# A change to a kernel

A Trainium2 kernel in raw Bass. Each change is traced through the code before it is run; then its result is given, and at the end why.

## The inputs

From the reference program:

~~~python
kernel_name = 'mk_perceiver_d1_seqx_r4_b4b042'
~~~

The reference program's inputs, by name, type and shape:

~~~text
x: float32 [4, 256, 256]
ctx_768: float32 [4, 4096, 192]
L0_xattn_Wq: float32 [256, 256]
L0_xattn_bq: float32 [256]
L0_xattn_Wk: float32 [192, 256]
L0_xattn_bk: float32 [256]
L0_xattn_Wv: float32 [192, 256]
L0_xattn_bv: float32 [256]
L0_xattn_Wo: float32 [256, 256]
L0_xattn_bo: float32 [256]
L0_attn_Wq: float32 [256, 256]
L0_attn_Wk: float32 [256, 256]
L0_attn_Wv: float32 [256, 256]
L0_attn_Wo: float32 [256, 256]
L0_ffn_W1: float32 [8, 256, 1024]
L0_ffn_b1: float32 [8, 1024]
L0_ffn_W2: float32 [8, 1024, 256]
L0_ffn_b2: float32 [8, 256]
L0_ffn_Wr: float32 [256, 8]
L0_ffn_br: float32 [8]
~~~

## The kernel

This version passes the check below. Parts that the changes do not touch are left out, as marked.

~~~python
from contextlib import ExitStack
import numpy as np
import concourse.bass as bass
from concourse import mybir
F32 = mybir.dt.float32
BF16 = mybir.dt.bfloat16
ALU = mybir.AluOpType
ACT = mybir.ActivationFunctionType
AX = mybir.AxisListType
P = 128
B, T, D = 4, 256, 256
S, DC = 4096, 192
H = 16
DH = D // H
NH = B * H
TOK = B * T
NT = TOK // P
FC = D // P
E, HID = 8, 1024
HC = HID // P
KB = 512
NBLK = B * S // KB
NC = S // P
VW = DH + 1
PARTS = 6 * DH
K_PART = (0, 0, 0, 1, 1, 2)
Q_PART = (0, 1, 2, 0, 1, 0)
SCALE = DH ** -0.5
CLAMP = 10000.0
EPS = 1e-5
LOW = 64.0
FLOOR = float(np.exp(-LOW))
def layer_norm_steps(dve, nc, sem, base, x, stats, mv, ve, first=None):
    for t in range(NT):
        last = dve.bn_stats(stats[:, t, :], x[:, t, :])
    last.then_inc(sem, 1)
    dve.wait_ge(sem, base + 1)
    for t in range(NT):
        last = dve.bn_aggr(mv[:, t, :], stats[:, t, :])
    last.then_inc(sem, 1)
    dve.wait_ge(sem, base + 2)
    dve.tensor_scalar(ve[:], mv[:, :, 1], EPS, None, ALU.add).then_inc(sem, 1)
def build_program(nc, a, out):
    with ExitStack() as life:
        def dram(name, shape, dt):
            return nc.dram_tensor(name, shape, dt).ap()
        def sem(name):
            return life.enter_context(nc.semaphore(name))
        psum = life.enter_context(nc.psum_tensor("psum", [P, 8, 512], F32))
        x_sb = life.enter_context(nc.sbuf_tensor("x_sb", [P, NT, D], F32))
        ident = life.enter_context(nc.sbuf_tensor("ident", [P, P], F32))
        identb = life.enter_context(nc.sbuf_tensor("identb", [P, P], BF16))
        ones_row = life.enter_context(nc.sbuf_tensor("ones_row", [1, P], F32))
# ... lines 54 to 58 left out
        o_all = life.enter_context(nc.sbuf_tensor("o_all", [P, FC, NH * DH], F32))
        xn = life.enter_context(nc.sbuf_tensor("xn", [P, NT, D], F32))
        xnT = life.enter_context(nc.sbuf_tensor("xnT", [P, FC, TOK], F32))
        k_parts = dram("k_parts", (3, NH, DH, S), BF16)
        q_parts = dram("q_parts", (3, NH, DH, T), BF16)
        v_heads = dram("v_heads", (B, H, P, NC, VW), F32)
        qk_rot = dram("qk_rot", (2, H, DH, TOK), F32)
        project_queries(nc, a, psum, x_sb, ident, identb, ones_row, neg_half, stats, mv, ve, rstd, xn, xnT, q_parts)
        project_context(nc, a, psum, k_parts, v_heads)
        cross_attention(nc, a, psum, identb, k_parts, q_parts, v_heads, o_all)
# ... lines 69 to 72 left out
def norm_and_turn(nc, which, psum, x, ident, neg_half, stats, mv, ve, rstd, xn, xnT, ready, done_sem, sem):
    s_stat, s_rstd, s_xn, s_turn = (sem(which + n) for n in ("_stat", "_rstd", "_xn", "_turn"))
    def dve(v):
# ... lines 76 to 78 left out
        for t in range(NT):
            v.tensor_scalar(xn[:, t, :], x[:, t, :], mv[:, t, 0:1], rstd[:, t:t + 1], ALU.subtract,
# ... lines 81 to 87 left out
    def pe(t_):
        for n in range(4):
            for k in range(4):
                t = 4 * (n % 2) + k
                t_.wait_ge(s_xn, t + 1)
                mm = t_.transpose(psum[:, n, k * P:k * P + P], xn[:, t, (n // 2) * P:(n // 2) * P + P], ident[:])
            mm.then_inc(s_turn, 1)
    return dve, pool, pe
def project_queries(nc, a, psum, x_sb, ident, identb, ones_row, neg_half, stats, mv, ve, rstd, xn, xnT, q_parts):
    with ExitStack() as life:
        def sb(name, shape, dt):
            return life.enter_context(nc.sbuf_tensor(name, shape, dt))
        def sem(name):
            return life.enter_context(nc.semaphore(name))
# ... lines 102 to 104 left out
        rest = sb("rest", [P, 4, 512], F32)
        parts = sb("parts", [P, 3, 4, 512], BF16)
        s_load, s_const, s_turned, s_q, s_full = (sem(n) for n in ("pq_load", "pq_const", "pq_turned", "pq_q", "pq_full"))
        s_hi, s_rest, s_mid, s_low, s_store = (sem(n) for n in ("pq_hi", "pq_rest", "pq_mid", "pq_low", "pq_store"))
        block = life.enter_context(nc.Block())
        norm_dve, norm_pool, norm_pe = norm_and_turn(
            nc, "ln1", psum, x_sb, ident, neg_half, stats, mv, ve, rstd, xn, xnT,
            lambda v: v.wait_ge(s_load, 16 * 4), s_turned, sem)
        @block.sync
        def _(sp):
            sp.dma_start(x_sb[:], a["x"].rearrange("(t p) d -> p t d", p=P)).then_inc(s_load, 16)
            sp.dma_start(ident[:], a["ident"]).then_inc(s_load, 16)
            sp.dma_start(wq[:], a["xq_w"].rearrange("(c p) n -> p c n", p=P)).then_inc(s_load, 16)
            sp.dma_start(bq[:], a["xq_b"]).then_inc(s_load, 16)
            sp.wait_ge(s_hi, 4)
            sp.wait_ge(s_low, 8)
            for part in range(3):
                for c in range(FC):
                    dst = q_parts[part].rearrange("(b c h) d t -> c (h d) b t", b=B, c=FC)[c]
                    src = parts[:, part, 2 * c:2 * c + 2, :].rearrange("p m (b t) -> p (m b) t", b=2)
# ... lines 125 to 127 left out
        def _(g):
# ... lines 129 to 133 left out
        def _(pe):
            norm_pe(pe)
            pe.wait_ge(s_turned, 4)
            for n in range(4):
                for c in range(FC):
                    mm = pe.matmul(psum[:, 4 + n, :], wq[:, c, (n // 2) * P:(n // 2) * P + P],
                                   xnT[:, c, (n % 2) * 512:(n % 2) * 512 + 512], start=(c == 0), stop=(c == FC - 1))
                mm.then_inc(s_q, 1)
        @block.scalar
        def _(act):
            for n in range(4):
                act.wait_ge(s_full, n + 1)
                act.copy(parts[:, 0, n, :], q_full[:, n, :]).then_inc(s_hi, 1)
            for n in range(4):
                act.wait_ge(s_rest, n + 1)
                act.copy(parts[:, 1, n, :], rest[:, n, :]).then_inc(s_mid, 1)
        @block.vector
        def _(v):
            norm_dve(v)
            v.tensor_copy(identb[:], ident[:])
# ... lines 154 to 157 left out
            for n in range(4):
                v.wait_ge(s_hi, n + 1)
                v.tensor_tensor(rest[:, n, :], q_full[:, n, :], parts[:, 0, n, :], ALU.subtract).then_inc(s_rest, 1)
            for n in range(4):
                v.wait_ge(s_mid, n + 1)
                v.tensor_tensor(parts[:, 2, n, :], rest[:, n, :], parts[:, 1, n, :], ALU.subtract).then_inc(s_low, 2)
def project_context(nc, a, psum, k_parts, v_heads):
    with ExitStack() as life:
        def sb(name, shape, dt):
            return life.enter_context(nc.sbuf_tensor(name, shape, dt))
        def sem(name):
            return life.enter_context(nc.semaphore(name))
# ... lines 170 to 174 left out
        parts = sb("kparts", [P, 2, 3, FC, KB], BF16)
        rest = sb("krest", [P, 2, FC, KB], F32)
        vals = sb("vals", [P, 2, H, 4, VW], F32)
        s_w, s_ones = sem("pc_w"), sem("pc_ones")
        s_ctx = [sem(f"pc_ctx{p}") for p in range(2)]
        s_k, s_v, s_hi, s_rest, s_mid, s_low, s_vals = (
            sem(n) for n in ("pc_k", "pc_v", "pc_hi", "pc_rest", "pc_mid", "pc_low", "pc_vals"))
        s_store = [sem(f"pc_store{p}") for p in range(2)]
        block = life.enter_context(nc.Block())
        def load(sp, n, p):
            sp.dma_start(ctx_a[:, p, :], a["ctxT"][n // 8, 0:P, bass.ds((n % 8) * KB, KB)]).then_inc(s_ctx[p], 16)
            sp.dma_start(ctx_b[0:R2, p, :], a["ctxT"][n // 8, P:DC, bass.ds((n % 8) * KB, KB)]).then_inc(s_ctx[p], 16)
        def store(sp, n, p):
# ... lines 188 to 190 left out
            kd = k_parts.rearrange("s (b c h) d t -> b (h d) s c t", b=B, c=FC)
            for c in range(FC):
                sp.dma_start(kd[n // 8, :, :, c, bass.ds((n % 8) * KB, KB)], parts[:, p, :, c, :]).then_inc(s_store[p], 16)
            sp.wait_ge(s_vals, 2 * (n + 1))
            vd = v_heads.rearrange("b h p c w -> b p h (c w)")
            sp.dma_start(vd[n // 8, :, :, bass.ds((n % 8) * 4 * VW, 4 * VW)],
                         vals[:, p].rearrange("p h c w -> p h (c w)")).then_inc(s_store[p], 16)
        @block.sync
        def _(sp):
# ... lines 200 to 205 left out
            for n in range(2):
                load(sp, n, n)
            with sp.Fori(0, NBLK // 2 - 1) as i:
                for p in range(2):
                    n = 2 * i + p
                    sp.wait_ge(s_v, 2 * (n + 1))
                    load(sp, n + 2, p)
# ... lines 213 to 218 left out
        def _(g):
# ... lines 220 to 223 left out
        def _(pe):
            pe.wait_ge(s_w, 16 * 6)
            pe.wait_ge(s_ones, 2)
            def work(i, p, first):
# ... lines 228 to 233 left out
                    pe.matmul(psum[:, 2 * p + c, :], w_b[:, 0, c * P:c * P + P], ctx_b[:, p, :], start=False,
                              stop=True).then_inc(s_k, 1)
                for m in range(2):
                    if not first:
                        pe.wait_ge(s_vals, 2 * (n - 2) + m + 1)
                    for k in range(2):
                        rows = slice((2 * m + k) * P, (2 * m + k) * P + P)
                        bank = psum[:, 4 + 2 * p + m, k * D:k * D + D]
                        pe.matmul(bank, ctx_a[:, p, rows], w_a[:, 1, :], start=True, stop=False)
                        mm = pe.matmul(bank, ctx_b[:, p, rows], w_b[:, 1, :], start=False, stop=True)
                    mm.then_inc(s_v, 1)
            for p in range(2):
                work(0, p, True)
            with pe.Fori(1, NBLK // 2) as i:
                for p in range(2):
                    work(i, p, False)
        @block.scalar
        def _(act):
            act.wait_ge(s_ones, 2)
            def work(i, p, first):
                n = 2 * i + p
                if not first:
                    act.wait_ge(s_store[p], 48 * i)
                for c in range(FC):
                    act.wait_ge(s_k, 2 * n + c + 1)
                    act.copy(parts[:, p, 0, c, :], psum[:, 2 * p + c, :]).then_inc(s_hi, 1)
                for m in range(2):
                    act.wait_ge(s_v, 2 * n + m + 1)
                    act.copy(vals[:, p, :, 2 * m:2 * m + 2, 0:DH],
                             psum[:, 4 + 2 * p + m, :].rearrange("p (c h d) -> p h c d", c=2, h=H)).then_inc(s_vals, 1)
                for c in range(FC):
                    act.wait_ge(s_rest, 2 * n + c + 1)
                    act.copy(parts[:, p, 1, c, :], rest[:, p, c, :]).then_inc(s_mid, 1)
            for p in range(2):
                work(0, p, True)
            with act.Fori(1, NBLK // 2) as i:
                for p in range(2):
                    work(i, p, False)
        @block.vector
        def _(v):
            def work(i, p, first):
                n = 2 * i + p
                for c in range(FC):
                    v.wait_ge(s_hi, 2 * n + c + 1)
                    if not first:
                        v.wait_ge(s_mid, 2 * (n - 2) + c + 1)
                        v.wait_ge(s_low, 2 * (n - 2) + c + 1)
                    v.tensor_tensor(rest[:, p, c, :], psum[:, 2 * p + c, :], parts[:, p, 0, c, :],
                                    ALU.subtract).then_inc(s_rest, 1)
                for c in range(FC):
                    v.wait_ge(s_mid, 2 * n + c + 1)
                    v.tensor_tensor(parts[:, p, 2, c, :], rest[:, p, c, :], parts[:, p, 1, c, :],
                                    ALU.subtract).then_inc(s_low, 1)
            for p in range(2):
                work(0, p, True)
            with v.Fori(1, NBLK // 2) as i:
# ... lines 290 to 511 stand in the diff
            return life.enter_context(nc.sbuf_tensor(name, shape, dt))
        def sem(name):
            return life.enter_context(nc.semaphore(name))
        w = sb(which + "_wo", [P, FC, D], F32)
        b = sb(which + "_bo", [1, D], F32)
        s_load, s_turn, s_oT, s_y, s_x = (sem(which + n) for n in ("_load", "_turn", "_oT", "_y", "_x"))
        loads = 1 if b_dram is None else 2
        block = life.enter_context(nc.Block())
        @block.sync
        def _(sp):
            sp.dma_start(w[:], w_dram.rearrange("(c p) n -> p c n", p=P)).then_inc(s_load, 16)
            if b_dram is not None:
                sp.dma_start(b[:], b_dram).then_inc(s_load, 16)
        @block.tensor
        def _(pe):
            pe.wait_ge(s_load, 16 * loads)
            for n in range(4):
                for k in range(4):
                    t = 4 * (n % 2) + k
                    src = o_all[:, t % 2, (t // 2) * D + (n // 2) * P:(t // 2) * D + (n // 2) * P + P]
                    mm = pe.transpose(psum[:, n, k * P:k * P + P], src, ident[:])
                mm.then_inc(s_turn, 1)
            pe.wait_ge(s_oT, 4)
            for t in range(NT):
                bank = psum[:, 4 + t // 2, (t % 2) * D:(t % 2) * D + D]
                for c in range(FC):
                    mm = pe.matmul(bank, oT[:, c, t * P:t * P + P], w[:, c, :], start=(c == 0),
                                   stop=(b_dram is None and c == FC - 1))
                if b_dram is not None:
                    mm = pe.matmul(bank, ones_row[:], b[:], start=False, stop=True)
                if t % 2:
                    mm.then_inc(s_y, 1)
        @block.vector
        def _(v):
            for n in range(4):
                v.wait_ge(s_turn, n + 1)
                v.tensor_copy(oT[:, n // 2, (n % 2) * 512:(n % 2) * 512 + 512], psum[:, n, :]).then_inc(s_oT, 1)
            for m in range(NT // 2):
                v.wait_ge(s_y, m + 1)
                v.tensor_tensor(x_sb[:, 2 * m:2 * m + 2, :], x_sb[:, 2 * m:2 * m + 2, :],
                                psum[:, 4 + m, :].rearrange("p (t d) -> p t d", t=2), ALU.add).then_inc(s_x, 1)
def self_attention(nc, a, psum, x_sb, ident, neg_half, stats, mv, ve, rstd, xn, xnT, qk_rot, o_all):
    with ExitStack() as outer:
        v_all = outer.enter_context(nc.sbuf_tensor("v_all", [P, NT, D], F32))
        with ExitStack() as life:
            def sb(name, shape, dt):
                return life.enter_context(nc.sbuf_tensor(name, shape, dt))
            def sem(name):
                return life.enter_context(nc.semaphore(name))
            w = sb("w_qkv", [P, 5, FC, D], F32)
            cos = sb("cos", [P, 512], F32)
            sin = sb("sin", [P, 512], F32)
            direct = sb("direct", [P, 8, 512], F32)
            swapped = sb("swapped", [P, 8, 512], F32)
            s_load, s_turned, s_mm, s_read, s_add, s_vmm, s_v, s_store = (
                sem(n) for n in ("sp_load", "sp_turned", "sp_mm", "sp_read", "sp_add", "sp_vmm", "sp_v", "sp_store"))
            block = life.enter_context(nc.Block())
            norm_dve, norm_pool, norm_pe = norm_and_turn(
                nc, "ln2", psum, x_sb, ident, neg_half, stats, mv, ve, rstd, xn, xnT, lambda v: None, s_turned, sem)
            @block.sync
            def _(sp):
                for n, name in enumerate(("sq_w", "sk_w", "sq_sw", "sk_sw", "sv_w")):
                    sp.dma_start(w[:, n], a[name].rearrange("(c p) n -> p c n", p=P)).then_inc(s_load, 16)
                sp.dma_start(cos[:], a["cos"]).then_inc(s_load, 16)
                sp.dma_start(sin[:], a["sin"]).then_inc(s_load, 16)
# ... lines 577 to 583 left out
            def _(g):
                norm_pool(g)
            @block.tensor
            def _(pe):
                norm_pe(pe)
                pe.wait_ge(s_turned, 4)
                pe.wait_ge(s_load, 16 * 7)
                for n in range(8):
# ... lines 592 to 594 left out
                    for sw in range(2):
                        for c in range(FC):
                            mm = pe.matmul(psum[:, 2 * (n % 4) + sw, :], w[:, 2 * sw + kind, c, fo * P:fo * P + P],
                                           xnT[:, c, half * 512:half * 512 + 512], start=(c == 0), stop=(c == FC - 1))
                    mm.then_inc(s_mm, 1)
                for t in range(NT):
                    if t % 2 == 0:
                        pe.wait_ge(s_read, 2 * (4 + t // 2) + 2)
                    for c in range(FC):
                        mm = pe.matmul(psum[:, t, 0:D], xnT[:, c, t * P:t * P + P], w[:, 4, c, :], start=(c == 0),
                                       stop=(c == FC - 1))
                    mm.then_inc(s_vmm, 1)
            @block.scalar
            def _(act):
                for t in range(NT):
                    act.wait_ge(s_vmm, t + 1)
                    act.copy(v_all[:, t, :], psum[:, t, 0:D]).then_inc(s_v, 1)
            @block.vector
            def _(v):
                norm_dve(v)
                v.wait_ge(s_load, 16 * 7)
# ... lines 616 to 621 left out
        with ExitStack() as life:
            def sb(name, shape, dt):
                return life.enter_context(nc.sbuf_tensor(name, shape, dt))
            def sem(name):
                return life.enter_context(nc.semaphore(name))
            qk = [sb(f"qk{s}", [DH, 2, T], F32) for s in range(4)]
            vh = [sb(f"vh{s}", [P, 2, DH], F32) for s in range(4)]
            mask = sb("mask", [P, 2 * T], F32)
            masked = sb("masked", [P, 2, 2 * T], F32)
            probs = sb("sprobs", [P, 2, 2, T], F32)
            probsT = sb("probsT", [P, 2, 3, P], F32)
            neg_m = sb("sneg_m", [P, 2, 2], F32)
# ... lines 634 to 636 left out
            s_raw = sem("sa_raw")
            s_mask = sem("sa_mask")
            s_load = [sem(f"sa_load{s}") for s in range(4)]
            s = {n: sem("sa_" + n) for n in ("s", "masked", "max", "exp", "turn", "pT", "o", "o_div", "o_read")}
            block = life.enter_context(nc.Block())
            @block.sync
            def _(sp):
                sp.dma_start(mask[:], a["mask"]).then_inc(s_mask, 16)
                def load(h, slot):
                    for k in range(2):
                        sp.dma_start(qk[slot][:, k, :], qk_rot[k, h % H, :, bass.ds((h // H) * T, T)]
                                     ).then_inc(s_load[slot], 16)
                    src = v_all[:, bass.ds((h // H) * 2, 2), bass.ds((h % H) * DH, DH)]
                    sp.dma_start(vh[slot][:], src).then_inc(s_load[slot], 16)
                for h in range(4):
                    load(h, h)
                with sp.Fori(1, NH // 4) as i:
                    for r in range(4):
                        sp.wait_ge(s["o"], 4 * i + r - 3)
                        load(4 * i + r, r)
            def periods(engine, step):
                for h in range(4):
                    step(0, h)
                with engine.Fori(1, NH // 4) as i:
                    for r in range(4):
                        step(i, r)
                for r in range(2):
                    step(NH // 4, r)
            def on(i, r, lag):
                h = 4 * i + r - lag
                return h, not isinstance(i, int) or 0 <= h < NH, not isinstance(i, int)
            @block.tensor
            def _(pe):
                def step(i, r):
                    h, live, loop = on(i, r, 0)
                    if live:
                        pe.wait_ge(s_load[r], 48 * (i + 1))
                        if loop or h >= 2:
                            pe.wait_ge(s["masked"], h - 1)
                        for qc in range(2):
                            mm = pe.matmul(psum[:, r % 2, qc * T:qc * T + T], qk[r][:, 0, qc * P:qc * P + P],
                                           qk[r][:, 1, :], start=True, stop=True)
                        mm.then_inc(s["s"], 1)
                    h, live, loop = on(i, r, 1)
                    if live:
                        par = (r - 1) % 2
                        pe.wait_ge(s["exp"], h + 1)
                        if loop or h >= 2:
                            pe.wait_ge(s["pT"], h - 1)
                        for k, (qc, kc) in enumerate(((0, 0), (1, 0), (1, 1))):
                            mm = pe.transpose(psum[:, 2 + par, k * P:k * P + P], probs[:, par, qc, kc * P:kc * P + P],
                                              ident[:])
                        mm.then_inc(s["turn"], 1)
                    h, live, loop = on(i, r, 2)
                    if live:
                        par, slot = r % 2, (r - 2) % 4
                        pe.wait_ge(s["pT"], h + 1)
                        if loop or h >= 2:
                            pe.wait_ge(s["o_read"], h - 1)
                        bank = psum[:, 4 + par, :]
                        pe.matmul(bank[:, 0:DH], probsT[:, par, 0, :], vh[slot][:, 0, :], start=True, stop=True)
                        pe.matmul(bank[:, DH:2 * DH], probsT[:, par, 1, :], vh[slot][:, 0, :], start=True, stop=False)
                        pe.matmul(bank[:, DH:2 * DH], probsT[:, par, 2, :], vh[slot][:, 1, :], start=False,
                                  stop=True).then_inc(s["o"], 1)
                periods(pe, step)
            @block.scalar
            def _(act):
                def step(i, r):
                    h, live, loop = on(i, r, 0)
                    if live:
                        act.wait_ge(s["max"], h + 1)
                        if loop or h >= 2:
                            act.wait_ge(s["turn"], h - 1)
                            act.wait_ge(s["o_div"], h - 1)
                        for qc in range(2):
                            last = act.activation(probs[:, r % 2, qc, :], masked[:, r % 2, qc * T:qc * T + T], ACT.Exp,
                                                  bias=neg_m[:, r % 2, qc:qc + 1], scale=SCALE,
                                                  accum_out=total[:, r % 2, qc:qc + 1])
                        last.then_inc(s["exp"], 1)
                    h, live, loop = on(i, r, 1)
                    if live:
                        par = (r - 1) % 2
# ... lines 719 to 721 left out
                        act.copy(probsT[:, par].rearrange("p k q -> p (k q)"), psum[:, 2 + par, 0:3 * P]).then_inc(s["pT"], 1)
                periods(act, step)
            @block.vector
            def _(v):
                v.wait_ge(s_mask, 16)
                def step(i, r):
                    h, live, loop = on(i, r, 0)
                    if live:
                        v.wait_ge(s["s"], h + 1)
                        if loop or h >= 2:
                            v.wait_ge(s["exp"], h - 1)
                        v.tensor_tensor(masked[:, r % 2, :], psum[:, r % 2, :], mask[:], ALU.min).then_inc(s["masked"], 1)
                        v.wait_ge(s["masked"], h + 1)
                        v.tensor_reduce(total_max[:, r % 2, :], masked[:, r % 2, :].rearrange("p (q k) -> p q k", q=2),
                                        AX.X, ALU.max).then_inc(s_raw, 1)
                        v.wait_ge(s_raw, h + 1)
                        v.tensor_scalar(neg_m[:, r % 2, :], total_max[:, r % 2, :], -SCALE, None,
                                        ALU.mult).then_inc(s["max"], 1)
                    h, live, loop = on(i, r, 2)
                    if live:
                        par = r % 2
                        v.wait_ge(s["o"], h + 1)
                        if loop or h >= 1:
                            v.wait_ge(s["o_read"], h)
                        v.reciprocal(recip[:], total[:, par, :]).then_inc(s["o_div"], 1)
                        v.wait_ge(s["o_div"], h + 1)
                        o = psum[:, 4 + par, 0:2 * DH].rearrange("p (q d) -> p q d", q=2)
                        v.tensor_tensor(o_all[:, :, bass.ds(h * DH, DH)], o,
                                        recip[:].unsqueeze(2).broadcast_to([P, 2, DH]), ALU.mult).then_inc(s["o_read"], 1)
                periods(v, step)
def experts(nc, a, psum, x_sb, ident, ones_row, neg_half, stats, mv, ve, rstd, xn, xnT, out):
    with ExitStack() as life:
        def sb(name, shape, dt):
            return life.enter_context(nc.sbuf_tensor(name, shape, dt))
        def sem(name):
            return life.enter_context(nc.semaphore(name))
# ... lines 758 to 775 left out
        s_b1, s_acc0b, s_gc = sem("ex_b1"), sem("ex_rec"), sem("ex_gate")
        s_load, s_turned, s_log, s_g, s_gexp, s_gT, s_gTc, s_b2, s_acc0 = (
            sem(n) for n in ("ex_load", "ex_turned", "ex_log", "ex_g", "ex_gexp", "ex_gT", "ex_gTc", "ex_b2", "ex_acc0"))
        s_w = [sem(f"ex_w{p}") for p in range(2)]
        s_up, s_gelu, s_down, s_acc, s_out = (sem(n) for n in ("ex_up", "ex_gelu", "ex_down", "ex_acc", "ex_out"))
        block = life.enter_context(nc.Block())
        norm_dve, norm_pool, norm_pe = norm_and_turn(
            nc, "ln3", psum, x_sb, ident, neg_half, stats, mv, ve, rstd, xn, xnT, lambda v: None, s_turned, sem)
        def load(sp, e, p):
            sp.dma_start(w1[p][:], a["e1_w"][e].rearrange("(c p) n -> p c n", p=P)).then_inc(s_w[p], 16)
            sp.dma_start(w2[p][:], a["e2_w"][e].rearrange("(c p) n -> p c n", p=P)).then_inc(s_w[p], 16)
        @block.sync
        def _(sp):
            sp.dma_start(wr[:], a["r_w"].rearrange("(c p) n -> p c n", p=P)).then_inc(s_load, 16)
            sp.dma_start(br[:], a["r_b"]).then_inc(s_load, 16)
            sp.dma_start(b1[:], a["e1_b"]).then_inc(s_load, 16)
            sp.dma_start(b2[:], a["e2_b"]).then_inc(s_load, 16)
# ... lines 793 to 802 left out
        def _(g):
            norm_pool(g)
        @block.tensor
        def _(pe):
            norm_pe(pe)
            pe.wait_ge(s_turned, 4)
            pe.wait_ge(s_load, 64)
            for t in range(NT):
# ... lines 811 to 813 left out
                mm = pe.matmul(bank, ones_row[:], br[:], start=False, stop=True)
            mm.then_inc(s_log, 1)
            pe.wait_ge(s_g, 7)
            for t in range(NT):
                mm = pe.transpose(psum[0:E, 5 + t // 4, (t % 4) * P:(t % 4) * P + P], gates[:, t, :], ident[:])
            mm.then_inc(s_gT, 1)
            pe.wait_ge(s_gTc, 1)
            for t in range(NT):
                mm = pe.matmul(psum[:, t // 2, (t % 2) * D:(t % 2) * D + D], gatesT[:, t * P:t * P + P], b2[:],
                               start=True, stop=True)
            mm.then_inc(s_b2, 1)
            pe.wait_ge(s_acc0, 1)
            def expert(i, p, first):
                e = 2 * i + p
                pe.wait_ge(s_w[p], 32 * (i + 1))
                for n in range(2 * HC):
# ... lines 830 to 833 left out
                    for c in range(FC):
                        mm = pe.matmul(psum[:, n % 4, :], w1[p][:, c, (n // 2) * P:(n // 2) * P + P],
                                       xnT[:, c, (n % 2) * 512:(n % 2) * 512 + 512], start=(c == 0), stop=(c == FC - 1))
                    mm.then_inc(s_up, 1)
                pe.wait_ge(s_gelu, 2 * HC * (e + 1))
                for t in range(NT):
                    if t >= 4 or not first:
                        pe.wait_ge(s_acc, NT * e + t - 3)
                    for c in range(HC):
                        mm = pe.matmul(psum[:, 4 + t % 4, 0:D], hid[:, c, t * P:t * P + P], w2[p][:, c, :],
                                       start=(c == 0), stop=(c == HC - 1))
                    mm.then_inc(s_down, 1)
# ... lines 846 to 851 left out
        def _(act):
            act.wait_ge(s_g, 4)
            act.activation(gate[:], shifted[:], ACT.Exp).then_inc(s_gexp, 1)
# ... lines 855 to 862 left out
            def bias(i, p, first):
                if not first:
                    act.wait_ge(s_gelu, 2 * HC * (2 * i + p))
                act.copy(b1_cur[:, p, :], b1[:, 2 * i + p, :]).then_inc(s_b1, 1)
# ... lines 867 to 876 left out
        def _(v):
# ... lines 878 to 917 left out
def constants():
# ... lines 919 to 924 left out
    for qc in range(2):
        mask[:, qc][np.arange(T)[None, :] > (qc * P + np.arange(P))[:, None]] = -big
    pick = np.zeros((P, VW), np.float32)
# ... lines 928 to 959 left out
~~~

## The check

Each version is built for the chip and then run in the instruction-level simulator with its race detector on. The run must end, and the outputs must be finite and agree with the reference within bounds. A version can fail by a data race, a semaphore race, a deadlock, NaN or inf, wrong values, a read of memory that it has not written, or a refusal by the build. The simulator fills memory that was never written with NaN and refuses most reads of bytes that still belong to an earlier tile.

## Change 1, to the kernel above

~~~diff
--- before.py
+++ after.py
@@ -290,222 +290,263 @@
                 for p in range(2):
                     work(i, p, False)
 def cross_attention(nc, a, psum, identb, k_parts, q_parts, v_heads, o_all):
-    SLOTS = 4
+    BUFS = 4
     with ExitStack() as life:
         def sb(name, shape, dt):
             return life.enter_context(nc.sbuf_tensor(name, shape, dt))
         def sem(name):
             return life.enter_context(nc.semaphore(name))
-        k_st = [sb(f"k_st{s}", [PARTS + 3, S], BF16) for s in range(SLOTS)]
-        q_st = [sb(f"q_st{s}", [PARTS + 3, T], BF16) for s in range(SLOTS)]
-        v_st = [sb(f"v_st{s}", [P, NC * VW], F32) for s in range(SLOTS)]
+        ROWS = PARTS + 4
+        k_st = [sb(f"k_st{n}", [ROWS, S], BF16) for n in range(BUFS)]
+        q_st = [sb(f"q_st{n}", [ROWS, T], BF16) for n in range(BUFS)]
+        v_st = [sb(f"v_st{n}", [P, NC * VW], F32) for n in range(BUFS)]
         probs = sb("probs", [P, 2, NC * T], F32)
-        mx = sb("mx", [P, 2, 16], F32)
-        neg_m = sb("neg_m", [P, 2, 2, 2], F32)
-        m_rest = sb("m_rest", [P, 2, 2, 2], F32)
-        m_parts = sb("m_parts", [P, 2, 2, 3], BF16)
+        mx = sb("mx", [P, 2, 8], F32)
+        raw_m = sb("raw_m", [P, 2], F32)
+        neg_m = sb("neg_m", [P, 2], F32)
+        m_rest = sb("m_rest", [P, 2], F32)
+        m_parts = sb("m_parts", [P, 2, 4], BF16)
+        flag = sb("flag", [P, 2], mybir.dt.int32)
         pv_sb = sb("pv_sb", [P, T], F32)
         pick = sb("pick", [P, VW], F32)
         recip = sb("recip", [P, 2], F32)
-        s_load = [sem(f"xa_load{s}") for s in range(SLOTS)]
-        names = ("const", "pick", "m_ready", "m_read", "chain", "parts", "turned", "row", "s_ready", "exp", "clamp",
-                 "pv", "pv_read", "o", "o_read", "o_div")
+        spare = sb("spare", [P, 1], F32)
+        s_kq = [sem(f"xa_kq{n}") for n in range(BUFS)]
+        s_vl = [sem(f"xa_vl{n}") for n in range(BUFS)]
+        names = ("const", "pick", "m_ready", "m_read", "raw", "neg", "high", "rest", "mid", "parts", "turned", "row",
+                 "flag", "s_ready", "exp", "clamp", "fixed", "parts0", "pv", "pv_read", "o", "o_div", "o_read")
         s = {n: sem("xa_" + n) for n in names}
-        NLOAD = 13
-        S_BANK, M_BANK, PV_BANK, MISC = 0, 3, 5, 7
+        S_BANK, M_BANK, PV_BANK, MISC = 0, 2, 6, 7
         block = life.enter_context(nc.Block())
-        def heads(engine, period):
-            for r in range(3):
+        def wait(engine, semaphore, value):
+            if not isinstance(value, int) or value > 0:
+                engine.wait_ge(semaphore, value)
+        def head(i, r):
+            h = BUFS * i + r
+            return h if not isinstance(h, int) or 0 <= h < NH else None
+        def periods(engine, slot):
+            def period(i, r):
+                for jj in range(8):
+                    slot(i, r, jj)
+            for r in range(-1, 3):
                 period(0, r)
-            with engine.Fori(0, NH // SLOTS - 1) as i:
-                for r in range(3, 3 + SLOTS):
+            with engine.Fori(0, NH // BUFS - 1) as i:
+                for r in range(3, 3 + BUFS):
                     period(i, r)
-            for r in range(3, 5):
-                period(NH // SLOTS - 1, r)
-        def flags(i, r):
-            h = 4 * i + r
-            fixed = isinstance(i, int)
-            return h, not fixed or h > 0, not fixed or h < NH, not fixed or h < NH - 1, fixed
+            for r in range(3, 6):
+                period(NH // BUFS - 1, r)
+        def stages(i, r, jj):
+            return (i, r + 1, jj), (i, r - (jj < 2), (jj - 2) % 8), (i, r - 1 - (jj < 4), (jj - 4) % 8)
         @block.sync
         def _(sp):
             sp.dma_start(pick[:], a["pick"]).then_inc(s["pick"], 16)
-            def load(h, slot):
+            def load(i, b):
+                h = BUFS * i + b
+                wait(sp, s["s_ready"], 16 * (h - BUFS + 1))
                 for g in range(6):
                     rows = slice(g * DH, g * DH + DH)
-                    sp.dma_start(k_st[slot][rows, :], k_parts[K_PART[g], h]).then_inc(s_load[slot], 16)
-                    sp.dma_start(q_st[slot][rows, :], q_parts[Q_PART[g], h]).then_inc(s_load[slot], 16)
-                sp.dma_start(v_st[slot][:], v_heads.rearrange("b h p c w -> (b h) p (c w)")[h]).then_inc(s_load[slot], 16)
-            for h in range(SLOTS):
-                load(h, h)
-            with sp.Fori(1, NH // SLOTS) as i:
-                for r in range(SLOTS):
-                    h = SLOTS * i + r
-                    sp.wait_ge(s["pv"], h - SLOTS + 1)
-                    load(h, r)
+                    sp.dma_start(k_st[b][rows, :], k_parts[K_PART[g], h]).then_inc(s_kq[b], 16)
+                    sp.dma_start(q_st[b][rows, :], q_parts[Q_PART[g], h]).then_inc(s_kq[b], 16)
+                wait(sp, s["pv"], 8 * (h - BUFS + 1))
+                sp.dma_start(v_st[b][:], v_heads.rearrange("b h p c w -> (b h) p (c w)")[h]).then_inc(s_vl[b], 16)
+            for b in range(BUFS):
+                load(0, b)
+            with sp.Fori(1, NH // BUFS) as i:
+                for b in range(BUFS):
+                    load(i, b)
         @block.gpsimd
         def _(g):
-            for k in k_st:
-                g.memset(k[PARTS:PARTS + 3, :], 1.0).then_inc(s["const"], 1)
+            for n in range(BUFS):
+                g.memset(k_st[n][PARTS:ROWS, :], 1.0).then_inc(s["const"], 1)
+                g.wait_ge(s["const"], 2 * n + 1)
+                g.memset(k_st[n][PARTS:PARTS + 1, :], 0.0).then_inc(s["const"], 1)
         @block.tensor
         def _(pe):
-            def values(h, r, jj):
-                par, slot = r % 2, r % SLOTS
+            def maxima(i, r, jj):
+                h, b = head(i, r), r % BUFS
+                if h is None:
+                    return
                 if jj == 0:
-                    if not isinstance(h, int) or h >= 2:
-                        pe.wait_ge(s["pv_read"], h - 1)
-                    else:
-                        pe.wait_ge(s["const"], SLOTS + 1)
-                pe.wait_ge(s["clamp"], 8 * h + jj + 1)
+                    pe.wait_ge(s_kq[b], 16 * 12 * (i + r // BUFS + 1))
+                wait(pe, s["m_read"], 8 * h + jj - 1)
+                qc, kb = jj // 4, 2 * (jj % 4)
+                for k in range(2):
+                    mm = pe.matmul(psum[:, M_BANK + 2 * (jj % 2) + k, :], q_st[b][0:PARTS, qc * P:qc * P + P],
+                                   k_st[b][0:PARTS, (kb + k) * 512:(kb + k + 1) * 512], start=True, stop=True)
+                mm.then_inc(s["m_ready"], 1)
+            def scores(i, r, jj):
+                h, b = head(i, r), r % BUFS
+                if h is None:
+                    return
+                if jj == 0:
+                    pe.wait_ge(s["row"], h + 1)
+                    pe.wait_ge(s["const"], 2 * BUFS)
+                for j in (2 * jj, 2 * jj + 1):
+                    wait(pe, s["exp"], 16 * h + j - 1)
+                    for k in range(2):
+                        c = 2 * j + k
+                        mm = pe.matmul(psum[:, S_BANK + j % 2, k * T:k * T + T], k_st[b][:, c * P:c * P + P],
+                                       q_st[b][:, :], start=True, stop=True)
+                    mm.then_inc(s["s_ready"], 1)
+            def values(i, r, jj):
+                h, b = head(i, r), r % BUFS
+                if h is None:
+                    return
+                if jj == 0:
+                    pe.wait_ge(s["clamp"], h + 1)
+                    pe.wait_ge(s_vl[b], 16 * (i + r // BUFS + 1))
+                    pe.wait_ge(s["fixed"], 1)
+                    wait(pe, s["pv_read"], h)
                 for g in range(4):
                     c = 4 * jj + g
-                    mm = pe.matmul(psum[32 * g:32 * g + VW, PV_BANK + par, 0:T], v_st[slot][:, c * VW:c * VW + VW],
-                                   probs[:, par, c * T:c * T + T], start=(jj == 0), stop=(jj == 7))
-                if jj == 7:
-                    mm.then_inc(s["pv"], 1)
-            def maxima(h, r, i, j):
-                slot = r % SLOTS
-                if j == 0:
-                    pe.wait_ge(s_load[slot], 16 * NLOAD * (i + r // SLOTS + 1))
-                if j >= 2 or not isinstance(h, int) or h > 0:
-                    pe.wait_ge(s["m_read"], 16 * h + j - 1)
-                qc, kb = j // 8, j % 8
-                pe.matmul(psum[:, M_BANK + j % 2, :], q_st[slot][0:PARTS, qc * P:qc * P + P],
-                          k_st[slot][0:PARTS, kb * 512:kb * 512 + 512], start=True, stop=True).then_inc(s["m_ready"], 1)
-            def turn_maxima(h, r):
+                    mm = pe.matmul(psum[32 * g:32 * g + VW, PV_BANK, 0:T], v_st[b][:, c * VW:c * VW + VW],
+                                   probs[:, r % 2, c * T:c * T + T], start=(jj == 0), stop=(jj == 7))
+                mm.then_inc(s["pv"], 1)
+            def turn_maxima(i, r):
+                h = head(i, r)
+                if h is None:
+                    return
                 pe.wait_ge(s["parts"], h + 1)
-                if not isinstance(h, int) or h >= 2:
-                    pe.wait_ge(s["o_read"], h - 1)
+                wait(pe, s["o_read"], h - 2)
                 for qc in range(2):
-                    mm = pe.matmul(psum[96:99, MISC, qc * P:qc * P + P], m_parts[:, r % 2, qc, :], identb[:],
+                    mm = pe.matmul(psum[96:100, MISC, qc * P:qc * P + P], m_parts[:, qc, :], identb[:],
                                    start=True, stop=True)
                 mm.then_inc(s["turned"], 1)
-            def scores(h, r, j):
-                slot = r % SLOTS
-                if j == 0:
-                    pe.wait_ge(s["row"], h + 1)
-                    pe.wait_ge(s["const"], SLOTS)
-                if j >= 3:
-                    pe.wait_ge(s["exp"], 16 * h + j - 2)
-                elif not isinstance(h, int) or h > 0:
-                    pe.wait_ge(s["exp"], 16 * h - (0, 2, 1)[j])
-                for k in range(2):
-                    c = 2 * j + k
-                    mm = pe.matmul(psum[:, S_BANK + j % 3, k * T:k * T + T], k_st[slot][:, c * P:c * P + P],
-                                   q_st[slot][:, :], start=True, stop=True)
-                mm.then_inc(s["s_ready"], 1)
-            def output(h):
+            def output(i, r):
+                h = head(i, r)
+                if h is None:
+                    return
                 pe.wait_ge(s["pv_read"], h + 1)
-                if not isinstance(h, int) or h >= 1:
-                    pe.wait_ge(s["o_read"], h)
+                wait(pe, s["o_read"], h)
+                if isinstance(h, int) and h > NH - 3:
+                    pe.wait_ge(s["flag"], NH)
+                else:
+                    pe.wait_ge(s["row"], h + 3)
+                    pe.wait_ge(s["flag"], h + 3)
                 for qc in range(2):
                     mm = pe.matmul(psum[:, MISC, 256 + qc * VW:256 + qc * VW + VW], pv_sb[:, qc * P:qc * P + P],
                                    pick[:], start=True, stop=True)
                 mm.then_inc(s["o"], 1)
-            def period(i, r):
-                h, before, now, after, fixed = flags(i, r)
-                if before:
-                    values(h - 1, r - 1, 0)
-                    values(h - 1, r - 1, 1)
-                if now:
-                    turn_maxima(h, r)
-                if before:
-                    values(h - 1, r - 1, 2)
-                    values(h - 1, r - 1, 3)
-                for jj in range(8):
-                    if now:
-                        scores(h, r, 2 * jj)
-                        scores(h, r, 2 * jj + 1)
-                    if after:
-                        maxima(h + 1, r + 1, i, 2 * jj)
-                        maxima(h + 1, r + 1, i, 2 * jj + 1)
-                    if before and jj < 4:
-                        values(h - 1, r - 1, 4 + jj)
-                    if before and jj == 6:
-                        output(h - 1)
+            def slot(i, r, jj):
+                of_max, of_scores, of_values = stages(i, r, jj)
+                maxima(*of_max)
+                if jj == 1:
+                    turn_maxima(i, r)
+                if jj == 5:
+                    output(i, r - 2)
+                scores(*of_scores)
+                values(*of_values)
             pe.wait_ge(s["pick"], 16)
-            for j in range(16):
-                maxima(0, 0, 0, j)
-            heads(pe, period)
+            periods(pe, slot)
         @block.scalar
         def _(act):
-            def period(i, r):
-                h, before, now, after, fixed = flags(i, r)
-                if now:
+            def exps(i, r, jj):
+                h = head(i, r)
+                if h is None:
+                    return
+                for j in (2 * jj, 2 * jj + 1):
+                    act.wait_ge(s["s_ready"], 16 * h + j + 1)
+                    if j % 2 == 0:
+                        wait(act, s["pv"], 8 * (h - 2) + jj + 1)
+                    act.activation(probs[:, r % 2, j * 512:j * 512 + 512], psum[:, S_BANK + j % 2, :],
+                                   ACT.Exp).then_inc(s["exp"], 1)
+            def slot(i, r, jj):
+                _, of_scores, _ = stages(i, r, jj)
+                exps(*of_scores)
+                h = head(i, r)
+                if jj == 1 and h is not None:
                     act.wait_ge(s["turned"], h + 1)
-                    act.copy(q_st[r % SLOTS][96:99, :], psum[96:99, MISC, 0:T]).then_inc(s["row"], 1)
-                for j in range(16):
-                    if now:
-                        act.wait_ge(s["s_ready"], 16 * h + j + 1)
-                        if j == 0 and (not fixed or h >= 2):
-                            act.wait_ge(s["pv"], h - 1)
-                        act.activation(probs[:, r % 2, j * 512:j * 512 + 512], psum[:, S_BANK + j % 3, :],
-                                       ACT.Exp).then_inc(s["exp"], 1)
-                    if before and j == 10:
-                        act.wait_ge(s["pv"], h)
-                        if not fixed or h >= 2:
-                            act.wait_ge(s["o"], h - 1)
-                        act.copy(pv_sb[:], psum[:, PV_BANK + (r - 1) % 2, 0:T]).then_inc(s["pv_read"], 1)
-            heads(act, period)
+                    wait(act, s["s_ready"], 16 * (h - 3))
+                    act.copy(q_st[r % BUFS][PARTS:PARTS + 4, :], psum[96:100, MISC, 0:T]).then_inc(s["row"], 1)
+                h = head(i, r - 2)
+                if jj == 4 and h is not None:
+                    act.wait_ge(s["pv"], 8 * (h + 1))
+                    wait(act, s["o"], h)
+                    act.copy(pv_sb[:], psum[:, PV_BANK, 0:T]).then_inc(s["pv_read"], 1)
+            periods(act, slot)
         @block.vector
         def _(v):
-            v.memset(psum[:, PV_BANK:PV_BANK + 2, 0:T], 0.0).then_inc(s["const"], 1)
-            def row_max(h, r, j):
-                v.wait_ge(s["m_ready"], 16 * h + j + 1)
-                v.tensor_reduce(mx[:, r % 2, j:j + 1], psum[:, M_BANK + j % 2, :], AX.X, ALU.max).then_inc(s["m_read"], 1)
-            def clamp(h, r, jj):
-                v.wait_ge(s["exp"], 16 * h + 2 * jj + 2)
-                p = probs[:, r % 2, jj * 1024:jj * 1024 + 1024]
-                v.tensor_scalar(p, p, 1.0, FLOOR, ALU.min, ALU.max).then_inc(s["clamp"], 1)
-            def chain(h, r, step):
-                par = r % 2
+            v.memset(psum[:, PV_BANK, 0:T], 0.0).then_inc(s["fixed"], 1)
+            flag_reg = life.enter_context(v.register("clip_flag"))
+            def row_max(i, r, jj):
+                h = head(i, r)
+                if h is None:
+                    return
+                v.wait_ge(s["m_ready"], 8 * h + jj + 1)
+                v.tensor_reduce(mx[:, r % 2, jj:jj + 1], psum[:, M_BANK + 2 * (jj % 2):M_BANK + 2 * (jj % 2) + 2, :],
+                                AX.XY, ALU.max).then_inc(s["m_read"], 1)
+            def chain(i, r, step):
+                h = head(i, r)
+                if h is None:
+                    return
+                inside, hi, mid, low = (m_parts[:, :, k] for k in range(4))
                 if step == 0:
-                    v.wait_ge(s["m_read"], 16 * h + 16)
+                    v.wait_ge(s["m_read"], 8 * h + 8)
+                    v.tensor_reduce(raw_m[:], mx[:, r % 2, :].rearrange("p (q k) -> p q k", q=2), AX.X, ALU.max,
+                                    negate=True).then_inc(s["raw"], 1)
+                elif step == 1:
+                    v.wait_ge(s["raw"], h + 1)
+                    wait(v, s["turned"], h)
+                    v.tensor_scalar(neg_m[:], raw_m[:], CLAMP - LOW, -CLAMP, ALU.min, ALU.max).then_inc(s["neg"], 1)
+                    v.tensor_scalar(hi, raw_m[:], CLAMP - LOW, -CLAMP, ALU.min, ALU.max).then_inc(s["high"], 1)
+                elif step == 2:
+                    v.wait_ge(s["neg"], h + 1)
+                    v.wait_ge(s["high"], h + 1)
+                    v.tensor_tensor(m_rest[:], neg_m[:], hi, ALU.subtract).then_inc(s["rest"], 1)
+                    v.tensor_tensor(inside, raw_m[:], neg_m[:], ALU.not_equal).then_inc(s["parts0"], 1)
+                elif step == 3:
+                    v.wait_ge(s["rest"], h + 1)
+                    v.tensor_copy(mid, m_rest[:]).then_inc(s["mid"], 1)
                 else:
-                    v.wait_ge(s["chain"], 5 * h + step)
-                raw, neg, rest = neg_m[:, par, 0], neg_m[:, par, 1], m_rest[:, par, 0]
-                hi, mid, low = (m_parts[:, par, :, k] for k in range(3))
-                if step == 0:
-                    v.tensor_reduce(raw, mx[:, par, :].rearrange("p (q k) -> p q k", q=2), AX.X, ALU.max,
-                                    negate=True).then_inc(s["chain"], 1)
-                elif step == 1:
-                    v.tensor_scalar(neg, raw, CLAMP - LOW, -CLAMP, ALU.min, ALU.max).then_inc(s["chain"], 1)
-                elif step == 2:
-                    v.tensor_copy(hi, neg).then_inc(s["chain"], 1)
-                elif step == 3:
-                    v.tensor_tensor(rest, neg, hi, ALU.subtract).then_inc(s["chain"], 1)
-                elif step == 4:
-                    v.tensor_copy(mid, rest).then_inc(s["chain"], 1)
-                else:
-                    v.tensor_tensor(low, rest, mid, ALU.subtract).then_inc(s["parts"], 1)
-            def finish(h):
+                    v.wait_ge(s["mid"], h + 1)
+                    v.wait_ge(s["parts0"], h + 1)
+                    v.tensor_tensor(low, m_rest[:], mid, ALU.subtract).then_inc(s["parts"], 1)
+            def read_flag(i, r):
+                h = head(i, r)
+                if h is None:
+                    return
+                v.wait_ge(s["turned"], h + 1)
+                v.tensor_reduce(flag[96:97, r % 2:r % 2 + 1], psum[96:97, MISC, 0:T], AX.X, ALU.max).then_inc(s["flag"], 1)
+            def clamp(i, r):
+                h = head(i, r)
+                if h is None:
+                    return
+                v.wait_ge(s["exp"], 16 * (h + 1))
+                v.wait_ge(s["flag"], h + 1)
+                v.memset(spare[:], 0.0)
+                v.reg_load(flag_reg, flag[96:97, r % 2:r % 2 + 1])
+                with v.If_ne(flag_reg, 0):
+                    p = probs[:, r % 2, :]
+                    v.tensor_scalar(p, p, 1.0, FLOOR, ALU.min, ALU.max).then_inc(s["clamp"], 1)
+                with v.Else():
+                    v.memset(spare[:], 0.0).then_inc(s["clamp"], 1)
+            def finish(i, r):
+                h = head(i, r)
+                if h is None:
+                    return
                 v.wait_ge(s["o"], h + 1)
+                wait(v, s["o_read"], h)
                 o = psum[:, MISC, 256:256 + 2 * VW].rearrange("p (q w) -> p q w", q=2)
                 v.reciprocal(recip[:], o[:, :, DH]).then_inc(s["o_div"], 1)
                 v.wait_ge(s["o_div"], h + 1)
                 v.tensor_tensor(o_all[:, :, bass.ds(h * DH, DH)], o[:, :, 0:DH],
                                 recip[:].unsqueeze(2).broadcast_to([P, 2, DH]), ALU.mult).then_inc(s["o_read"], 1)
-            def period(i, r):
-                h, before, now, after, fixed = flags(i, r)
-                for jj in range(8):
-                    if after:
-                        row_max(h + 1, r + 1, 2 * jj)
-                        row_max(h + 1, r + 1, 2 * jj + 1)
-                    if after and jj == 7:
-                        chain(h + 1, r + 1, 0)
-                    if now and jj > 0:
-                        clamp(h, r, jj - 1)
-                if after:
-                    for step in range(1, 6):
-                        chain(h + 1, r + 1, step)
-                if now:
-                    clamp(h, r, 7)
-                if before:
-                    finish(h - 1)
-            for j in range(16):
-                row_max(0, 0, j)
-            for step in range(6):
-                chain(0, 0, step)
-            heads(v, period)
+            def slot(i, r, jj):
+                of_max, _, _ = stages(i, r, jj)
+                if jj == 0:
+                    chain(i, r, 0)
+                    chain(i, r, 1)
+                row_max(*of_max)
+                if jj == 0:
+                    chain(i, r, 2)
+                    chain(i, r, 3)
+                    chain(i, r, 4)
+                if jj == 2:
+                    read_flag(i, r)
+                    clamp(i, r - 1)
+                if jj == 6:
+                    finish(i, r - 2)
+            periods(v, slot)
 def attention_output(nc, which, w_dram, b_dram, psum, x_sb, ident, ones_row, o_all, oT):
     with ExitStack() as life:
         def sb(name, shape, dt):
~~~

### Trace

1. Hunks in diff order.
 - `SLOTS`→`BUFS` (still 4). `k_st` and `q_st` grow from 99 to 100 partitions; bytes per partition are unchanged.
 - `mx`, `neg_m` and `m_rest` shrink. New tiles: `raw_m`, `flag` (int32), `spare`. `m_parts` becomes `[P,2,4]`.
 - `s_load` splits into `s_kq` and `s_vl`. New semaphores are added, among them `raw`, `neg`, `high`, `rest`, `mid`, `parts0`, `flag` and `fixed`.
 - Banks: S 0-1, M 2-5, PV 6 (one bank), MISC 7.
 - Schedule: `periods`/`stages`, r from -1 to 2, a loop with r 3..6, then r 3..5 at i=15.
 - Sync: K/Q loads gated by `s_ready`, V loads by `pv`.
 - Pool: ones, then a zero row 96.
 - PE, ACT and DVE stages are rewritten. The clamp becomes conditional on a register.

2. Schedule bounds. Does each head run once per stage? The preamble gives h=-1..2. The loop `Fori(0, 15)` with r=3..6 gives 3..62, and the tail gives 63, 64, 65. Maxima run on r+1: heads 0..63, then None. Scores at r=64, jj 0-1 finish head 63. Values of 63 take period 64 jj 4-7 and period 65 jj 0-3; then come the PV copy at jj 4, `output` at jj 5 and `finish` at jj 6. All heads are covered.

3. Loads. `wait(sp, s["s_ready"], 16 * (h - BUFS + 1))` for h=4 is 16, all scores of head 0, and head 0's maxima were issued before them on the PE. `maxima` waits `16 * 12 * (i + r // BUFS + 1)`: for h=4 reached as i=0, r=4 that is 384, two full loads. V waits `pv` 8·(h-3), all eight increments of head h-4. Load h+1 sits behind V of h, which needs values(h-4) from period h-2 jj 3. Maxima(h+1) come in period h, so no cycle forms.

4. Constant rows. Is the Pool count safe? With n=1 the wait is 3, and only three increments have been issued by then, so all are done. PE waits for 8. K rows are 0,1,1,1 against Q rows flag, hi, mid, low, so the flag contributes 0·flag and the three parts add. The order matches `inside, hi, mid, low`. Both operands have 100 partitions, starting at 0.

5. Maxima. For jj=2, h=0 the wait is `m_read` 1, the read of banks 2-3 from jj=0. For h=5, jj=0 it is 39, the read of index 38, same bank pair. `row_max` reduces `[P,2,512]` over XY into one column. `chain` step 0 waits 8h+8 and reads eight columns. Closed.

6. Chain hazards. Vector needs a wait or an explicit drain for a read-after-write on itself; the Trainium skill's VectorE page measures stale reads between two consecutive DVE ops with no semaphore. Step 1 waits `raw`; step 2 waits `neg` and `high`; step 3 waits `rest`; step 4 waits `mid` and `parts0`. `m_parts` is single-buffered: the first write to it (`hi`) follows `wait(v, s["turned"], h)`, so PE's read of head h-1 is complete. `raw_m` is rewritten only after its readers `neg`, `high` and `parts0` were waited for. `m_rest`'s last reader carries `parts`, covered through `turned`.

7. Scores and probabilities. Scores j waits `exp` 16h+j-1, which frees bank j%2. `exps` waits `pv` 8(h-2)+jj+1, exactly the slice jj·1024 that values(h-2,jj) read. For h=2, jj=0 that is 1. Values wait `clamp` h+1, which DVE raises after `exp` 16(h+1) in either branch. Exactly one increment fires per head. Closed.

8. PV bank. Values(h,0) runs at PE period h+1 jj 4 and waits `pv_read` h. ACT copies h-1 at the same jj after exps(h+1,2), whose scores PE issues before `values`. `output(h-2)` was in period h, so the `o` wait is met. No deadlock. Partitions 17..31 of each quadrant are zeroed by the memset under `fixed`, so `pv_sb` holds no NaN.

9. MISC bank. Turn(h) writes 96:100, columns 0..255, after `o_read` h-2, meaning heads up to h-3, which are all earlier outputs. `output(h-2)` waits `row` and `flag` at h+1; the tail uses `flag` 64, with `row` 64 already met by scores(63,0). Turn(1) after read_flag(0): DVE issues read_flag(0) before chain(1), and `parts` comes from the later instruction on that strict FIFO queue.

10. Question: ACT's row copy and DVE's `read_flag` both wait `turned` h+1 and both read bank 7 on partition 96. Nothing orders them. The Trainium skill's PSUM page counts read against read in one bank × quadrant as a collision. Whether the check's race detector flags two reads is not shown; as data they are both reads, and values do not change. This stays open as a possible B.

11. Conditional clamp. `flag` is written by a max of 0/1 values into int32; `reg_load` follows `wait_ge(s["flag"], h + 1)` and a memset. Column r%2 is rewritten two heads later, after the branch has consumed the register. `spare` is written by consecutive memsets without a wait. Both write zeros from one FIFO engine and nothing reads them; a strict detector could object. The Trainium skill does not say whether a register load accepts partition 96.

12. Values when unclipped: raw equals neg, so scores minus the maximum are at most about 0, and dropped flooring is at e^-64. When clipped, the whole head is clamped as before. Numerically equivalent. PSUM operands of `not_equal`: none. `read_flag` has one PSUM input.

13. Weighing. Counts, buffers and order close everywhere, and no deadlock or wrong value appears. The riskiest new access is `read_flag` on bank 7, closed against PE writes by the `flag` wait in `output` and by `parts` before the next turn. The unordered ACT/DVE read pair and the `spare` rewrites are the residual routes to B. A pass is expected, with that reservation.

Verdict before the run: it passes the check (chance of passing: 62 in 100).

### Result

The version failed with a data race.

~~~text
PsumBankConflict: PSUM bank conflict (core 0): DVE READ(psum) and the earlier Activation READ(psum) both use PSUM bank 7, partitions 96-127, and nothing orders them: the earlier instruction is Activation instruction #201 and engine DVE is only synchronized with Activation instructions through #200.
Prior Instruction I-2107 : ACT TensorCopy wait:S[xa_turned]>=1 out=[dt.bfloat16@q_st0_set+24576:[[256, 4], [1, 256]]] in=[dt.float32@psum_set+396800:[[4096, 4], [1, 256]]]  update:S[xa_row]++1
Current Instruction I-2735 : DVE TensorReduce wait:S[xa_turned]>=1 out=[dt.int32@flag_set+192:[[2, 1], [1, 1]]] in=[dt.float32@psum_set+396800:[[4096, 1], [1, 256]]] op=AluOpType.max axis=AxisListType.X  update:S[xa_flag]++1
~~~

## Trying a fix

Step 10 found this pair: I-2107 is ACT's row copy, I-2735 is DVE's `read_flag`; both wait only `xa_turned` 1 and read bank 7, partitions 96-127. DVE knows Activation through #200, not #201. `read_flag` must also wait for `row` h+1, which the copy raises.

~~~diff
--- before.py
+++ after.py
@@ -507,4 +507,5 @@
                     return
                 v.wait_ge(s["turned"], h + 1)
+                v.wait_ge(s["row"], h + 1)
                 v.tensor_reduce(flag[96:97, r % 2:r % 2 + 1], psum[96:97, MISC, 0:T], AX.X, ALU.max).then_inc(s["flag"], 1)
             def clamp(i, r):
~~~

Each head raises `row` once, so h+1 puts the flag read after its own copy. The next turn follows both reads. The copy at jj 1 needs no later DVE work: its preceding exps belong to head h-1, which the following clamp awaits anyway. `finish` is ordered through `output`. No new cycle appears. Hidden risks remain in the register load from partition 96, the branch, and the unwaited rewrites of `spare`. Chance of passing: 77 in 100.

The patched version failed with a data race.

~~~text
RaceCondition: Single-core race (core 0)
WRITE(spare) without proper synchronization with prior op WRITE(spare) which is DVE instruction #207, but this WRITE is only synchronized with DVE instructions through #203.
Prior Instruction I-2773 : DVE Memset wait:S[xa_flag]>=1 out=[dt.float32@spare_set:[[1, 128], [1, 1]]] mode=Const constant=0 
Current Instruction I-2779 : DVE Memset out=[dt.float32@spare_set:[[1, 128], [1, 1]]] mode=Const constant=0  update:S[xa_clamp]++1
~~~

### A second try, on top of the first

The bank conflict is gone; a second fault it hid now shows, one that step 11 raised. In `clamp`, `v.memset(spare[:], 0.0)` (I-2773, DVE #207) follows the wait for `xa_flag` 1 and raises nothing. The Else branch then rewrites `spare` in I-2779, which raises `xa_clamp`. DVE is synchronized with its own instructions only through #203, so nothing orders the two writes; queue order is not accepted as completion. A repair can let DVE see the first memset finish. A new semaphore, raised by it once per head and awaited at h+1 before `reg_load`, does so for either branch. Between heads, `parts` and `turned` order the writes; for the last head, `clamp`, `s_ready` and `exp` do.

~~~diff
--- before.py
+++ after.py
@@ -315,5 +315,5 @@
         s_vl = [sem(f"xa_vl{n}") for n in range(BUFS)]
         names = ("const", "pick", "m_ready", "m_read", "raw", "neg", "high", "rest", "mid", "parts", "turned", "row",
-                 "flag", "s_ready", "exp", "clamp", "fixed", "parts0", "pv", "pv_read", "o", "o_div", "o_read")
+                 "flag", "s_ready", "exp", "clamp", "fixed", "parts0", "pv", "pv_read", "o", "o_div", "o_read", "spare")
         s = {n: sem("xa_" + n) for n in names}
         S_BANK, M_BANK, PV_BANK, MISC = 0, 2, 6, 7
@@ -515,5 +515,6 @@
                 v.wait_ge(s["exp"], 16 * (h + 1))
                 v.wait_ge(s["flag"], h + 1)
-                v.memset(spare[:], 0.0)
+                v.memset(spare[:], 0.0).then_inc(s["spare"], 1)
+                v.wait_ge(s["spare"], h + 1)
                 v.reg_load(flag_reg, flag[96:97, r % 2:r % 2 + 1])
                 with v.If_ne(flag_reg, 0):
~~~

The first memset raises `spare` once for each head, so the wait for h+1 covers exactly it and the Else memset starts ordered. The wait depends only on an earlier DVE instruction, so no cycle is added. The register load now also follows the memset that waited for `flag`. The remaining risks are one more semaphore, a write order between heads that rests on a longer chain, and faults in stages the simulator has not reached. Chance of passing: 77 in 100.

The patched version passed the check.

The run confirms that neither the reported bank conflict nor the reported race on `spare` remains; the patched version was not run on a chip. The patch orders both pairs by real waits and keeps the conditional clamp. The `row` wait removes a fault that a chip could meet; for the two memsets the `spare` wait only quiets the check, because both memsets write zeros and nothing reads them. It gives up any overlap of `read_flag` with the row copy. The `spare` wait also holds the clipped branch, which has no second memset. No other printed place needs mending, and no run tested the semaphore hunk apart from the `row` wait.

## Why change 1 failed

Two rules decide the case. The Trainium skill's PSUM page requires order between two engines on one bank × 32-partition quadrant, reads against reads included. Before the change DVE in `cross_attention` read bank 7 only in `finish`, after `o`. PE raised `o` for head h-1 only after `scores(h, r, 0)` had waited for `row` h+1 (after the last head there is no later row copy), and the next turn waited for `o_read`, so ACT's copy and DVE's read never stood unordered.

The second rule comes from the first try's message: the check also wants synchronization between two writes of one address on DVE, even when both write zeros and nothing reads them. Before the change there was no `spare`.

A run on a chip would be harmed if the bank accesses overlap: the page measured ScalarE-read with VectorE-read raising `PSUM_COLLISION` on 20/20 executes, with colliding readers mostly getting wrong data. This kernel on a chip: not run.

The trace in hindsight. Step 10 found the exact pair and cited the right rule, then went wrong with "as data they are both reads, and values do not change" and left it open. The page it relied on says colliding reads mostly return wrong data. Both waits on `turned` are printed and equal, and no other wait links the two reads, so the step should have closed as a failure. Step 13 then ranked an unordered conflict below a pass, and its claim that order closes everywhere is false. Its "closed against PE writes" is true, but those waits hold back only PE, which is not in the conflict.

Step 11's suspicion of the unwaited `spare` rewrites was hidden by the first stop and confirmed by the first try's run: a strict detector does object. Step 11's doubt about a register load from partition 96 is answered for the build and the simulator only: the patched version keeps that load and passed.

To carry over. When a change adds a second engine's read of a PSUM bank, check that a wait orders it against every other engine's access to that bank and quadrant, reads included; two waits on the same producer's semaphore order neither reader against the other. Check scratch tiles too: the race detector wants two writes of one address on DVE to be ordered by more than their queue, even if nothing reads them.
